# A change to a kernel

A Trainium2 kernel in raw Bass. Each change is traced through the code before it is run; then its result is given, and at the end why.

## The inputs

From the reference program:

~~~python
kernel_name = 'mk_dlrm_tower_d1_rec_r8_4e8bcf'
~~~

The reference program's inputs, by name, type and shape:

~~~text
r_gnn_feature: float32 [512, 128]
ids: int32 [512, 33]
tbl_0: float32 [1250, 128]
tbl_1: float32 [12500, 128]
tbl_2: float32 [1000, 128]
tbl_3: float32 [12500, 128]
tbl_4: float32 [1000, 128]
tbl_5: float32 [12500, 128]
tbl_6: float32 [1000, 128]
tbl_7: float32 [12500, 128]
tbl_8: float32 [125000, 128]
tbl_9: float32 [12500, 128]
tbl_10: float32 [1250, 128]
tbl_11: float32 [1000, 128]
tbl_12: float32 [1000, 128]
tbl_13: float32 [12500, 128]
tbl_14: float32 [1250, 128]
tbl_15: float32 [12500, 128]
tbl_16: float32 [1000, 128]
tbl_17: float32 [1250, 128]
tbl_18: float32 [12500, 128]
tbl_19: float32 [1250, 128]
tbl_20: float32 [1000, 128]
tbl_21: float32 [1000, 128]
tbl_22: float32 [1000, 128]
tbl_23: float32 [1000, 128]
tbl_24: float32 [1250, 128]
tbl_25: float32 [1250, 128]
tbl_26: float32 [1250, 128]
tbl_27: float32 [1250, 128]
tbl_28: float32 [1000, 128]
tbl_29: float32 [1250, 128]
tbl_30: float32 [1000, 128]
tbl_31: float32 [1250, 128]
tbl_32: float32 [1000, 128]
W_top1: float32 [384, 512]
b_top1: float32 [512]
W_top2: float32 [512, 256]
b_top2: float32 [256]
W_top3: float32 [256, 1]
L0_rec_attn_W: float32 [128, 128]
L0_rec_attn_b: float32 [128]
~~~

## The kernel

This version passes the check below. Lines that stand in the diff are not repeated here, as marked.

~~~python
from contextlib import ExitStack
import numpy as np
import concourse.bass as bass
from concourse import mybir
BATCH = 512
FIELDS = 33
DIM = 128
TILE = 128
TILES = BATCH // TILE
SHIFTS = FIELDS // 2
PAIRS = SHIFTS * FIELDS
WIDE = FIELDS + SHIFTS
QUAD = 4
QUADS = TILE // QUAD
BODIES = QUADS // 2
DIRECT = 6
SPLIT = SHIFTS - DIRECT
DCOLS = DIRECT * FIELDS
SCOLS = SPLIT * FIELDS
HALF = PAIRS // 2
BANK = 512
# ... lines 22 to 27 stand in the diff
XFIELDS = 4
PRO = 10
SIDE = 2 * GROUPS + 2
HID1 = 512
HID2 = 256
def field_attention_tower(nc, gnn, ids, tables, w1, b1, w2, b2, w3, attn_w, attn_b, out):
    f32 = mybir.dt.float32
    f32r = mybir.dt.float32r
    ALU = mybir.AluOpType
    ACT = mybir.ActivationFunctionType
    AX = mybir.AxisListType.X
    AP = bass.AP
    rows_dram = nc.dram_tensor("rows_scratch", (TILES, TILE, FIELDS * DIM), f32)
    square_dram = nc.dram_tensor("square_scratch", (TILES, TILE, SQUARE), f32)
    with ExitStack() as ctx:
        def sb(name, shape, dt=f32):
            return ctx.enter_context(nc.sbuf_tensor(name, shape, dt))
        def sem(name):
            return ctx.enter_context(nc.semaphore(name))
        ids_sb = sb("ids_sb", [128, TILES, FIELDS], mybir.dt.int32)
        rows = sb("rows", [128, FIELDS, DIM])
        stage = sb("stage", [128, XFIELDS * DIM])
        emb = [sb(f"emb{i}", [128, TILE * WIDE]) for i in range(3)]
        prod_d = sb("prod_d", [128, 2, QUAD * DCOLS])
        prod_s = sb("prod_s", [128, 2, QUAD * SCOLS])
        high = sb("high", [128, 2, QUAD * SCOLS], f32r)
        low = sb("low", [128, 2, QUAD * SCOLS], f32r)
        fm = sb("fm", [128, 2, QUAD * PAIRS])
        gnn_sb = sb("gnn_sb", [128, TILES, DIM])
        gT = sb("gT", [128, BATCH])
        diag = [sb(f"diag{i}", [128, QUADS * QUAD * 32]) for i in range(2)]
        pick = sb("pick", [128, 2, QUAD * 32])
        wn = sb("wn", [128, DIM])
        wT = sb("wT", [128, 128])
        w_hi = sb("w_hi", [128, 128], f32r)
        w_lo = sb("w_lo", [128, 128], f32r)
        ident = sb("ident", [128, 128])
        attn_b_sb = sb("attn_b_sb", [128, 1])
        scores = sb("scores", [128, PAIRS])
        expd = sb("expd", [128, PAIRS])
        neg_max = sb("neg_max", [128, 1])
        total = sb("total", [128, 1])
        inv_total = sb("inv_total", [128, 1])
        square = sb("square", [128, WIDE * FIELDS])
        folded = expd
        yrows = sb("yrows", [2 * FIELDS, YPAIRS, DIM])
        ymat = sb("ymat", [2 * FIELDS, YPAIRS, YCOLS])
        ytmp = sb("ytmp", [128, 2, YPAIRS * FIELDS])
        z_raw = sb("z_raw", [128, BATCH])
# ... lines 77 to 83 stand in the diff
        h2 = fm[:, :, :].rearrange("p a n -> p (a n)")[:, 4 * BATCH:6 * BATCH]
        y_sb = ytmp[0:1, :, :].rearrange("p h n -> p (h n)")[:, 0:BATCH]
        ps = ctx.enter_context(nc.psum_tensor("ps", [128, 4, BANK], f32))
        ps_sc = ctx.enter_context(nc.psum_tensor("ps_sc", [128, 2, BANK], f32))
        ps_y = ctx.enter_context(nc.psum_tensor("ps_y", [128, 2, BANK], f32))
        s_ids = sem("s_ids")
        s_wload = sem("s_wload")
        s_mlpload = sem("s_mlpload")
        s_ident = sem("s_ident")
        s_zero = sem("s_zero")
        s_field = [sem(f"s_field{i}") for i in range(9)]
        s_gather = sem("s_gather")
        s_rows_out = sem("s_rows_out")
        s_stage = sem("s_stage")
        s_emb = sem("s_emb")
        s_diag = sem("s_diag")
        s_pick = [sem("s_pick0"), sem("s_pick1")]
        s_split_w = sem("s_split_w")
        s_prod_d = sem("s_prod_d")
        s_prod_s = sem("s_prod_s")
        s_high = sem("s_high")
        s_low = sem("s_low")
        s_main = sem("s_main")
        s_relu = sem("s_relu")
        s_xpose = sem("s_xpose")
        s_copied = sem("s_copied")
        s_scores = sem("s_scores")
        s_sc_out = sem("s_sc_out")
        s_max = sem("s_max")
        s_exp = sem("s_exp")
        s_inv = sem("s_inv")
# ... lines 115 to 124 stand in the diff
        def segments():
            for t in range(TILES):
                for k, n in ((0, 1), (1, 1), (2, 1), (3, 1), (4, 1), (FIRST_SIDE, 1), (FIRST_SIDE + 1, 1), (FIRST_SIDE + 2, GROUPS - 2),
                             (LAST_SIDE, 1), (LAST_SIDE + 1, 1), (LAST_SIDE + 2, 1)):
                    yield t, k, n
        def run(eng, body):
            for t, k, n in segments():
                if n == 1:
                    body(t, k, k)
                else:
                    with eng.Fori(0, n) as i:
                        body(t, k + i, k)
        def wait(eng, s, v):
            if not isinstance(v, int) or v > 0:
                eng.wait_ge(s, v)
        def side_x(t, k0):
# ... lines 141 to 146 stand in the diff
            sp.dma_start(ids_sb[:, :, :], ids.rearrange("(t p) f -> p t f", p=128)).then_inc(s_ids, 16)
            sp.dma_start(wn[:, :], attn_w).then_inc(s_wload, 16)
            sp.dma_start(gnn_sb[:, :, :], gnn.rearrange("(t p) a -> p t a", p=128)).then_inc(s_wload, 16)
            sp.dma_start(attn_b_sb[:, :], attn_b.rearrange("(a o) -> a o", o=1)).then_inc(s_wload, 16)
            with nc.allow_non_contiguous_dma(reason="a few hundred words of biases and output weights"):
                sp.dma_start(w3_sb[:, :], w3.rearrange("(c p) o -> p (c o)", p=128)).then_inc(s_mlpload, 16)
                sp.dma_start(b1_sb[:, :], b1.rearrange("(c p) -> p c", p=128)).then_inc(s_mlpload, 16)
                sp.dma_start(b2_sb[:, :], b2.rearrange("(c p) -> p c", p=128)).then_inc(s_mlpload, 16)
            def pick_load(t, k, q):
                sp.wait_ge(s_diag, t + 1)
                wait(sp, s_scores, 2 * (BODIES * t + k) + q - 1)
                sp.dma_start(pick[:, q, :], diag[t % 2][:, bass.ds((2 * k + q) * 128, 128)]).then_inc(s_pick[q], 16)
            def side_loads(t, g):
                wait(sp, s_y, 2 * (GROUPS * t + g))
                for r in range(2):
                    lane = slice(FIELDS * r, FIELDS * (r + 1))
                    src = AP(tensor=rows_dram, offset=t * TILE * FIELDS * DIM + (16 * g + r) * FIELDS * DIM,
                             ap=[[DIM, FIELDS], [2 * FIELDS * DIM, YPAIRS], [1, DIM]])
                    sp.dma_start(yrows[lane, :, :], src).then_inc(s_ylo, 16)
                    src = AP(tensor=square_dram, offset=t * TILE * SQUARE + (16 * g + r) * SQUARE,
                             ap=[[FIELDS, FIELDS], [2 * SQUARE, YPAIRS], [1, FIELDS]])
                    sp.dma_start(ymat[lane, :, lane], src).then_inc(s_ylo, 16)
            def body(t, k, k0):
                pick_load(t, k, 0)
                pick_load(t, k, 1)
                if FIRST_SIDE - 1 <= k0 < LAST_SIDE and t < TILES - 1:
                    if k0 == FIRST_SIDE - 1:
                        sp.wait_ge(s_gather, 16 * FIELDS * (t + 1))
                    sp.wait_ge(s_xpose, PRO + SIDE * t + 2 * (k - FIRST_SIDE + 1))
                    if k0 == LAST_SIDE - 1:
                        sp.dma_start(stage[:, 0:DIM], rows[:, FIELDS - 1, :]).then_inc(s_stage, 16)
                    else:
                        sp.dma_start(stage[:, :], rows[:, bass.ds(XFIELDS * (k - FIRST_SIDE + 1), XFIELDS), :]
                                     .rearrange("p f d -> p (f d)")).then_inc(s_stage, 16)
                if FIRST_SIDE - 1 <= k0 < LAST_SIDE - 1 and t > 0:
                    if k0 == FIRST_SIDE - 1:
                        sp.wait_ge(s_rows_out, 16 * t)
                        sp.wait_ge(s_square_out, 32 * t)
                    side_loads(t - 1, k - FIRST_SIDE + 1)
            for t in range(TILES):
# ... lines 187 to 192 stand in the diff
                    sp.dma_start(w2_sb, w2.rearrange("(c p) n -> p c n", p=128)).then_inc(s_mlpload, 16)
                with sp.Fori(FIRST_SIDE, LAST_SIDE - 1) as k:
# ... lines 195 to 205 stand in the diff
        def _(pool):
            pool.memset(ident[:, :], 0.0).then_inc(s_ident, 1)
            pool.wait_ge(s_ident, 1)
            pool.affine_select(out=ident[:, :], in_=ident[:, :], compare_op=ALU.not_equal, fill=1.0,
                               base=0, pattern=[[-1, 128]], channel_multiplier=1).then_inc(s_ident, 1)
            def gather(t, f):
# ... lines 212 to 222 stand in the diff
            for i, s in enumerate(s_field):
                pool.wait_ge(s, 16 * min(XFIELDS, FIELDS - XFIELDS * i))
            pool.dma_start(rows_dram[0], rows[:, :, :].rearrange("p f d -> p (f d)")).then_inc(s_rows_out, 16)
            for t in range(1, TILES):
                pool.wait_ge(s_rows_out, 16 * t)
                if t == 1:
                    pool.wait_ge(s_xpose, PRO)
                else:
                    pool.wait_ge(s_stage, 16 * (GROUPS + 1) * (t - 1))
                for f in range(FIELDS):
                    gather(t, f).then_inc(s_gather, 16)
# ... lines 234 to 242 stand in the diff
            nc.vector.memset(diag[1][:, :], 0.0).then_inc(s_zero, 1)
            nc.vector.memset(square[:, :], 0.0).then_inc(s_zero, 1)
            nc.vector.memset(ymat[:, :, :], 0.0).then_inc(s_zero, 1)
            dve.wait_ge(s_split_w, 2)
            nc.vector.tensor_tensor(w_lo[:, :], wT[:, :], w_hi[:, :], ALU.subtract).then_inc(s_split_w, 1)
            def products(dst, t, k, q, first, count):
                e, row = emb[t % 3], TILE * WIDE
                at = (2 * k + q) * WIDE
                a = AP(tensor=e, offset=at, ap=[[row, 128], [32 * WIDE, QUAD], [0, count], [1, FIELDS]])
                b = AP(tensor=e, offset=at + first, ap=[[row, 128], [32 * WIDE, QUAD], [1, count], [1, FIELDS]])
                o = dst.rearrange("p (g s i) -> p g s i", g=QUAD, i=FIELDS)
                return nc.vector.tensor_tensor(o, a, b, ALU.mult)
            def low_half(n, q):
                wait(dve, s_prod_s, n + 1)
                wait(dve, s_high, n + 1)
                wait(dve, s_main, 3 * (n - 1))
                nc.vector.tensor_tensor(low[:, q, :], prod_s[:, q, :], high[:, q, :],
                                        ALU.subtract).then_inc(s_low, 1)
            def y_half(t, g, h):
                at = 2 * (GROUPS * t + g) + h
                dve.wait_ge(s_y, at + 1)
                wait(dve, s_z, at - 1)
                e = AP(tensor=emb[t % 3], offset=(16 * g + 8 * h) * WIDE,
                       ap=[[TILE * WIDE, 128], [WIDE, 8], [1, FIELDS]])
                nc.vector.tensor_tensor(ytmp[:, h, :].rearrange("p (b i) -> p b i", i=FIELDS), e,
                                        ps_y[:, h, 0:8 * FIELDS].rearrange("p (b i) -> p b i", i=FIELDS),
                                        ALU.mult).then_inc(s_ymul, 1)
                dve.wait_ge(s_ymul, at + 1)
                nc.vector.tensor_reduce(z_raw[:, bass.ds(TILE * t + 16 * g + 8 * h, 8)],
                                        ytmp[:, h, :].rearrange("p (b i) -> p b i", i=FIELDS),
                                        axis=AX, op=ALU.add).then_inc(s_z, 1)
            def softmax_max(t):
                dve.wait_ge(s_sc_out, t + 1)
                nc.vector.tensor_reduce(neg_max[:, :], scores[:, :], axis=AX, op=ALU.max,
                                        negate=True).then_inc(s_max, 1)
            def softmax_scale(t):
                dve.wait_ge(s_exp, t + 1)
                nc.vector.reciprocal(inv_total[:, :], total[:, :]).then_inc(s_inv, 1)
                dve.wait_ge(s_inv, t + 1)
                wait(dve, s_square_out, 32 * t)
                band = AP(tensor=square, offset=FIELDS,
                          ap=[[WIDE * FIELDS, 128], [FIELDS, SHIFTS], [FIELDS + 1, FIELDS]])
                nc.vector.tensor_scalar(band, expd[:, :].rearrange("p (s i) -> p s i", i=FIELDS),
                                        inv_total[:, 0:1], None, ALU.mult).then_inc(s_band, 1)
                dve.wait_ge(s_band, t + 1)
                nc.vector.tensor_tensor(folded[:, :], square[:, 0:SHIFTS * FIELDS],
                                        square[:, SQUARE:SQUARE + SHIFTS * FIELDS], ALU.add).then_inc(s_square, 1)
# ... lines 290 to 307 stand in the diff
            run(dve, body)
# ... lines 309 to 323 stand in the diff
            def make_diag(t, copied):
                act.wait_ge(s_copied, copied)
                if t >= 2:
                    for q in range(2):
                        act.wait_ge(s_pick[q], 16 * BODIES * (t - 1))
                dst = AP(tensor=diag[t % 2], offset=0, ap=[[QUADS * 128, 128], [129, QUADS], [32, QUAD]])
                src = AP(tensor=gT, offset=TILE * t, ap=[[BATCH, 128], [1, QUADS], [32, QUAD]])
                nc.scalar.activation(dst, src, ACT.Copy).then_inc(s_diag, 1)
            act.wait_ge(s_xpose, 1)
            nc.scalar.activation(wT[:, :], ps[:, 0, 0:128], ACT.Copy).then_inc(s_split_w, 1)
            nc.scalar.activation(gT[:, 0:TILE], ps[:, 0, 128:256], ACT.Copy).then_inc(s_copied, 1)
            act.wait_ge(s_split_w, 1)
            nc.scalar.activation(w_hi[:, :], wT[:, :], ACT.Copy).then_inc(s_split_w, 1)
            act.wait_ge(s_zero, 4)
            make_diag(0, 1)
# ... lines 339 to 346 stand in the diff
                if j == 0:
                    wait(act, s_scores, n - 1)
                if j == 0:
                    dst = AP(tensor=fm, offset=q * QUAD * PAIRS,
                             ap=[[2 * QUAD * PAIRS, 128], [2 * PAIRS, 2], [PAIRS, 2], [1, DCOLS]])
                    src = ps[:, 2 * slot:2 * slot + 2, 0:2 * DCOLS].rearrange("p c (g n) -> p c g n", g=2)
                else:
                    dst = AP(tensor=fm, offset=q * QUAD * PAIRS + 2 * (j - 1) * PAIRS + DCOLS,
                             ap=[[2 * QUAD * PAIRS, 128], [PAIRS, 2], [1, SCOLS]])
                    src = ps[:, 2 * slot:2 * slot + 2, 0:SCOLS]
                nc.scalar.activation(dst, src, ACT.Relu, bias=attn_b_sb[:, 0:1]).then_inc(s_relu, 1)
            def high_half(n, q):
                act.wait_ge(s_prod_s, n + 1)
                wait(act, s_main, 3 * (n - 1))
                wait(act, s_low, n - 1)
                nc.scalar.activation(high[:, q, :], prod_s[:, q, :], ACT.Copy).then_inc(s_high, 1)
            def scores_out(t):
                act.wait_ge(s_scores, QUADS * (t + 1))
                wait(act, s_exp, t)
                nc.scalar.activation(scores[:, :].rearrange("p (c n) -> p c n", c=2), ps_sc[:, :, 0:HALF],
                                     ACT.Copy).then_inc(s_sc_out, 1)
            def exponentials(t):
                act.wait_ge(s_max, t + 1)
# ... lines 370 to 400 stand in the diff
                if n == 1:
                    body(t, k, k, t if k else t - 1, (k - 1) % BODIES, (k - 1) % BODIES)
# ... lines 403 to 425 stand in the diff
            pe.wait_ge(s_wload, 48)
            nc.tensor.transpose(ps[:, 0, 0:128], wn[:, :], ident[:, :])
            nc.tensor.transpose(ps[:, 0, 128:256], gnn_sb[:, 0, :], ident[:, :]).then_inc(s_xpose, 1)
            for v in range(1, PRO):
                f, n = XFIELDS * (v - 1), min(XFIELDS, FIELDS - XFIELDS * (v - 1))
                pe.wait_ge(s_field[v - 1], 16 * n)
                if v >= 2:
                    pe.wait_ge(s_copied, v - 1)
                for c in range(n):
                    last = nc.tensor.transpose(ps[:, 2 * (v % 2), c * TILE:(c + 1) * TILE],
# ... lines 436 to 463 stand in the diff
                                                    prod_d[:, q, c * 2 * DCOLS:(c + 1) * 2 * DCOLS],
                                                    start=True, stop=True)
                    else:
                        for a, (w, p) in enumerate(((w_hi, high), (w_hi, low), (w_lo, high))):
                            for c in range(2):
                                g = 2 * (j - 1) + c
                                last = nc.tensor.matmul(ps[:, 2 * slot + c, 0:SCOLS], w[:, :],
                                                        p[:, q, g * SCOLS:(g + 1) * SCOLS],
# ... lines 472 to 488 stand in the diff
                for c in range(2):
                    for g in range(QUAD):
                        last = nc.tensor.matmul(ps_sc[32 * g:32 * g + 32, c, 0:HALF],
                                                pick[:, q, 32 * g:32 * g + 32],
                                                fm[:, q, g * PAIRS + c * HALF:g * PAIRS + (c + 1) * HALF],
                                                start=first, stop=last_quad)
                last.then_inc(s_scores, 1)
            def y_multiply(t, g, h):
                at = 2 * (GROUPS * t + g) + h
                if h == 0:
                    pe.wait_ge(s_ylo, 64 * (GROUPS * t + g + 1))
                wait(pe, s_ymul, at - 1)
                for m in range(YPAIRS // 2):
                    last = nc.tensor.matmul(ps_y[:, h, m * YCOLS:(m + 1) * YCOLS], yrows[:, YPAIRS // 2 * h + m, :],
                                            ymat[:, YPAIRS // 2 * h + m, :], start=True, stop=True)
                last.then_inc(s_y, 1)
# ... lines 505 to 547 stand in the diff
    from concourse import mybir as _mybir
    from concourse.bass_utils import run_bass_kernel_spmd as _run
    nc = _bacc.Bacc("TRN2", target_bir_lowering=False, num_devices=1)
    arrays, aps = {}, {}
    for name, value in inputs.items():
        a = _np.ascontiguousarray(value)
        arrays[f"in_{name}_dram"] = a
        aps[name] = nc.dram_tensor(f"in_{name}_dram", a.shape, _mybir.dt.from_np(a.dtype), kind="ExternalInput").ap()
    out = nc.dram_tensor("out_0_dram", (BATCH, 1), _mybir.dt.float32, kind="ExternalOutput").ap()
    field_attention_tower(nc, aps["r_gnn_feature"], aps["ids"], [aps[f"tbl_{f}"] for f in range(FIELDS)],
                          aps["W_top1"], aps["b_top1"], aps["W_top2"], aps["b_top2"], aps["W_top3"],
                          aps["L0_rec_attn_W"], aps["L0_rec_attn_b"], out)
    r = _run(nc, [arrays], core_ids=[0])
    return r.results[0]["out_0_dram"]
~~~

## The check

Each version is built for the chip and then run in the instruction-level simulator with its race detector on. The run must end, and the outputs must be finite and agree with the reference within bounds. A version can fail by a data race, a semaphore race, a deadlock, NaN or inf, wrong values, a read of memory that it has not written, or a refusal by the build. The simulator fills memory that was never written with NaN and refuses most reads of bytes that still belong to an earlier tile.

## Change 1, to the kernel above

~~~diff
--- before.py
+++ after.py
@@ -22,6 +22,8 @@
 GROUPS = 8
 YPAIRS = 8
 YCOLS = 2 * FIELDS
+TPAIRS = TILE // 4
+EARLY = BATCH - TILE
 SQUARE = FIELDS * FIELDS
 FIRST_SIDE = 5
 LAST_SIDE = FIRST_SIDE + GROUPS
@@ -77,7 +79,10 @@
         w3_sb = sb("w3_sb", [128, 2])
         b1_sb = sb("b1_sb", [128, 4])
         b2_sb = sb("b2_sb", [128, 2])
-        zT = scores[:, 0:BATCH]
+        tail_rows = [v[0:2 * FIELDS, 0:TPAIRS * DIM].rearrange("p (m d) -> p m d", d=DIM)
+                     for v in (rows[:, :, :].rearrange("p f d -> p (f d)"), emb[1])]
+        tail_mat = emb[2][0:2 * FIELDS, 0:2 * TPAIRS * YCOLS].rearrange("p (m i) -> p m i", i=YCOLS)
+        zT = emb[1][:, TPAIRS * DIM:TPAIRS * DIM + BATCH]
         w1_sb = diag[0][:, 0:3 * HID1].rearrange("p (c n) -> p c n", c=3)
         w2_sb = diag[0][:, 3 * HID1:3 * HID1 + 4 * HID2].rearrange("p (c n) -> p c n", c=4)
         h1 = fm[:, :, :].rearrange("p a n -> p (a n)")[:, 0:4 * BATCH]
@@ -115,10 +120,17 @@
         s_band = sem("s_band")
         s_square = sem("s_square")
         s_square_out = sem("s_square_out")
+        s_square_last = sem("s_square_last")
         s_ylo = sem("s_ylo")
         s_y = sem("s_y")
         s_ymul = sem("s_ymul")
         s_z = sem("s_z")
+        s_tail_rows = sem("s_tail_rows")
+        s_tail_zero = sem("s_tail_zero")
+        s_tail_mat = sem("s_tail_mat")
+        s_tail_y = sem("s_tail_y")
+        s_tail_ymul = sem("s_tail_ymul")
+        s_tail_z = sem("s_tail_z")
         s_mlp = sem("s_mlp")
         s_mlpact = sem("s_mlpact")
         s_out = sem("s_out")
@@ -141,6 +153,10 @@
             return t < TILES - 1 and FIRST_SIDE <= k0 <= LAST_SIDE
         def side_y(t, k0):
             return t > 0 and FIRST_SIDE <= k0 < LAST_SIDE
+        def store_square(eng, t, stored):
+            dst = square_dram[t]
+            eng.dma_start(dst[:, 0:SHIFTS * FIELDS], folded[:, :]).then_inc(stored, 16)
+            eng.dma_start(dst[:, SHIFTS * FIELDS:SQUARE], square[:, SHIFTS * FIELDS:SQUARE]).then_inc(stored, 16)
         block = ctx.enter_context(nc.Block())
         @block.sync
         def _(sp):
@@ -187,6 +203,14 @@
                 for k in range(FIRST_SIDE):
                     body(t, k, k)
                 if t == TILES - 1:
+                    sp.wait_ge(s_rows_out, 16 * TILES)
+                    sp.wait_ge(s_stage, 16 * (GROUPS + 1) * (TILES - 1))
+                    sp.wait_ge(s_z, 2 * GROUPS * (TILES - 2))
+                    for h in range(2):
+                        for r in range(2):
+                            src = AP(tensor=rows_dram, offset=(t * TILE + 2 * TPAIRS * h + r) * FIELDS * DIM,
+                                     ap=[[DIM, FIELDS], [2 * FIELDS * DIM, TPAIRS], [1, DIM]])
+                            sp.dma_start(tail_rows[h][FIELDS * r:FIELDS * (r + 1), :, :], src).then_inc(s_tail_rows, 16)
                     for q in range(2):
                         sp.wait_ge(s_pick[q], 16 * BODIES * t)
                     sp.dma_start(w1_sb, w1.rearrange("(c p) n -> p c n", p=128)).then_inc(s_mlpload, 16)
@@ -195,11 +219,17 @@
                     body(t, k, FIRST_SIDE)
                 for k in range(LAST_SIDE - 1, BODIES):
                     body(t, k, k)
-            sp.wait_ge(s_rows_out, 16 * TILES)
-            sp.wait_ge(s_square_out, 32 * TILES)
-            with sp.Fori(0, GROUPS) as g:
-                side_loads(TILES - 1, g)
-            sp.wait_ge(s_mlpact, 8)
+            t = TILES - 1
+            sp.wait_ge(s_square, TILES)
+            store_square(sp, t, s_square_last)
+            sp.wait_ge(s_square_last, 32)
+            sp.wait_ge(s_tail_zero, 1)
+            for r in range(2):
+                lane = slice(FIELDS * r, FIELDS * (r + 1))
+                src = AP(tensor=square_dram, offset=(t * TILE + r) * SQUARE,
+                         ap=[[FIELDS, FIELDS], [2 * SQUARE, 2 * TPAIRS], [1, FIELDS]])
+                sp.dma_start(tail_mat[lane, :, lane], src).then_inc(s_tail_mat, 16)
+            sp.wait_ge(s_mlpact, 16)
             sp.dma_start(out.rearrange("b o -> o b"), y_sb).then_inc(s_out, 16)
             sp.wait_ge(s_out, 16)
         @block.gpsimd
@@ -212,11 +242,6 @@
                 return pool.indirect_dma_start(
                     out=rows[:, f, :], out_offset=None, in_=tables[f],
                     in_offset=bass.IndirectOffsetOnAxis(ap=ids_sb[:, t, f:f + 1], axis=0))
-            def store_square(t):
-                pool.wait_ge(s_square, t + 1)
-                dst = square_dram[t].rearrange("b (j i) -> b (j i)", i=FIELDS)
-                pool.dma_start(dst[:, 0:SHIFTS * FIELDS], folded[:, :]).then_inc(s_square_out, 16)
-                pool.dma_start(dst[:, SHIFTS * FIELDS:], square[:, SHIFTS * FIELDS:SQUARE]).then_inc(s_square_out, 16)
             pool.wait_ge(s_ids, 16)
             for f in range(FIELDS):
                 gather(0, f).then_inc(s_field[f // XFIELDS], 16)
@@ -234,9 +259,12 @@
                 pool.wait_ge(s_gather, 16 * FIELDS * t)
                 pool.dma_start(rows_dram[t], rows[:, :, :].rearrange("p f d -> p (f d)")).then_inc(s_rows_out, 16)
                 if t >= 2:
-                    store_square(t - 2)
-            store_square(TILES - 2)
-            store_square(TILES - 1)
+                    pool.wait_ge(s_square, t - 1)
+                    store_square(pool, t - 2, s_square_out)
+            pool.wait_ge(s_square, TILES - 1)
+            store_square(pool, TILES - 2, s_square_out)
+            pool.wait_ge(s_z, 2 * GROUPS * (TILES - 1))
+            pool.memset(tail_mat, 0.0).then_inc(s_tail_zero, 1)
         @block.vector
         def _(dve):
             nc.vector.memset(diag[0][:, :], 0.0).then_inc(s_zero, 1)
@@ -290,18 +318,22 @@
             def body(t, k, k0):
                 if k0 == 0:
                     dve.wait_ge(s_emb, t + 1)
+                    if t == 0:
+                        dve.wait_ge(s_copied, PRO)
                 if t > 0 and k0 == 2:
                     softmax_max(t - 1)
                 if t > 0 and k0 == 3:
                     softmax_scale(t - 1)
                 for q in range(2):
                     n = 2 * (BODIES * t + k) + q
+                    if t == 0 and k0 == 0 and q == 0:
+                        products(prod_d[:, q, :], t, k, q, 1, DIRECT).then_inc(s_prod_d, 1)
                     wait(dve, s_low, n - 1)
                     products(prod_s[:, q, :], t, k, q, DIRECT + 1, SPLIT).then_inc(s_prod_s, 1)
                     if t > 0 or k0 > 0 or q > 0:
                         low_half(n - 1, 1 - q)
-                    wait(dve, s_main, 3 * (n - 2) + 1)
-                    products(prod_d[:, q, :], t, k, q, 1, DIRECT).then_inc(s_prod_d, 1)
+                        wait(dve, s_main, 3 * (n - 2) + 1)
+                        products(prod_d[:, q, :], t, k, q, 1, DIRECT).then_inc(s_prod_d, 1)
                     if t > 0 and FIRST_SIDE < k0 <= LAST_SIDE:
                         y_half(t - 1, k - FIRST_SIDE - 1, q)
             dve.wait_ge(s_zero, 4)
@@ -309,15 +341,26 @@
             low_half(2 * BODIES * TILES - 1, 1)
             softmax_max(TILES - 1)
             softmax_scale(TILES - 1)
-            with dve.Fori(0, GROUPS) as g:
-                y_half(TILES - 1, g, 0)
-                y_half(TILES - 1, g, 1)
+            for g in range(GROUPS):
+                bank = (ps_y, ps_sc)[g % 2]
+                dve.wait_ge(s_tail_y, g + 1)
+                wait(dve, s_z, 2 * GROUPS * (TILES - 1))
+                e = AP(tensor=emb[(TILES - 1) % 3], offset=16 * g * WIDE,
+                       ap=[[TILE * WIDE, 128], [8 * WIDE, 2], [WIDE, 8], [1, FIELDS]])
+                wait(dve, s_tail_z, g)
+                nc.vector.tensor_tensor(ytmp[:, :, :].rearrange("p h (b i) -> p h b i", i=FIELDS), e,
+                                        bank[:, :, 0:8 * FIELDS].rearrange("p h (b i) -> p h b i", i=FIELDS),
+                                        ALU.mult).then_inc(s_tail_ymul, 1)
+                dve.wait_ge(s_tail_ymul, g + 1)
+                nc.vector.tensor_reduce(z_raw[:, EARLY + 16 * g:EARLY + 16 * (g + 1)],
+                                        ytmp[:, :, :].rearrange("p h (b i) -> p (h b) i", i=FIELDS),
+                                        axis=AX, op=ALU.add).then_inc(s_tail_z, 1)
         @block.scalar
         def _(act):
             def emb_copy(e, f, n, src):
                 dst = AP(tensor=e, offset=f, ap=[[TILE * WIDE, 128], [1, n], [WIDE, TILE]])
-                return nc.scalar.activation(dst, src.rearrange("p (f b) -> p f b", b=TILE), ACT.Copy)
-            def emb_finish(t, copied):
+                return nc.scalar.activation(dst, src, ACT.Copy)
+            def emb_repeat(t, copied):
                 act.wait_ge(s_copied, copied)
                 v = emb[t % 3][:, :].rearrange("p (b f) -> p b f", f=WIDE)
                 nc.scalar.activation(v[:, :, FIELDS:WIDE], v[:, :, 0:SHIFTS], ACT.Copy).then_inc(s_emb, 1)
@@ -339,8 +382,10 @@
             for v in range(1, PRO):
                 f, n = XFIELDS * (v - 1), min(XFIELDS, FIELDS - XFIELDS * (v - 1))
                 act.wait_ge(s_xpose, v + 1)
-                emb_copy(emb[0], f, n, ps[:, 2 * (v % 2), 0:n * TILE]).then_inc(s_copied, 1)
-            emb_finish(0, PRO)
+                emb_copy(emb[0], f, n, ps[:, 2 * (v % 2), 0:n * TILE].rearrange("p (f b) -> p f b", b=TILE))\
+                    .then_inc(s_copied, 1)
+                if f + n == SHIFTS:
+                    emb_repeat(0, v + 1)
             act.wait_ge(s_wload, 48)
             def relu(n, q, j, slot):
                 act.wait_ge(s_main, 3 * n + j + 1)
@@ -370,31 +415,37 @@
                 wait(act, s_square_out, 32 * t)
                 nc.scalar.activation(expd[:, :], scores[:, :], ACT.Exp, bias=neg_max[:, 0:1],
                                      accum_out=total[:, 0:1]).then_inc(s_exp, 1)
-            def drain_quad(t, k, k0, q):
+            def drain_start(t, k, q):
                 n = 2 * (BODIES * t + k) + q
-                x = side_x(t, k0)
-                for j in range(3):
-                    relu(n, q, j, j % 2 if x else (3 * q + j) % 2)
-                if x:
+                relu(n, q, 0, (3 * q) % 2)
+                relu(n, q, 1, (3 * q + 1) % 2)
+            def drain_end(t, k, k0, q):
+                n = 2 * (BODIES * t + k) + q
+                slot = q % 2
+                relu(n, q, 2, slot)
+                if side_x(t, k0):
                     v = PRO + SIDE * t + 2 * (k - FIRST_SIDE) + q
                     act.wait_ge(s_xpose, v + 1)
                     if k0 < LAST_SIDE:
                         emb_copy(emb[(t + 1) % 3], XFIELDS * (k - FIRST_SIDE) + 2 * q, 2,
-                                 ps[:, 2, 0:2 * TILE]).then_inc(s_copied, 1)
+                                 ps[:, 2 * slot:2 * slot + 2, SCOLS:SCOLS + TILE]).then_inc(s_copied, 1)
                     elif q == 0:
-                        emb_copy(emb[(t + 1) % 3], FIELDS - 1, 1, ps[:, 2, 0:TILE]).then_inc(s_copied, 1)
-                        emb_finish(t + 1, v + 1)
+                        emb_copy(emb[(t + 1) % 3], FIELDS - 1, 1,
+                                 ps[:, 2 * slot:2 * slot + 1, SCOLS:SCOLS + TILE]).then_inc(s_copied, 1)
+                        emb_repeat(t + 1, v + 1)
                     else:
-                        nc.scalar.activation(gT[:, TILE * (t + 1):TILE * (t + 2)], ps[:, 2, 0:TILE],
-                                             ACT.Copy).then_inc(s_copied, 1)
+                        nc.scalar.activation(gT[:, TILE * (t + 1):TILE * (t + 2)],
+                                             ps[:, 2 * slot, SCOLS:SCOLS + TILE], ACT.Copy).then_inc(s_copied, 1)
                         make_diag(t + 1, v + 1)
             def body(t, k, k0, dt, dk, dk0):
                 for q in range(2):
                     if dt >= 0:
-                        drain_quad(dt, dk, dk0, q)
+                        drain_start(dt, dk, q)
                     if q == 0 and t > 0 and k0 == 1:
                         scores_out(t - 1)
                     high_half(2 * (BODIES * t + k) + q, q)
+                    if dt >= 0:
+                        drain_end(dt, dk, dk0, q)
                 if t > 0 and k0 == 2:
                     exponentials(t - 1)
             for t, k, n in segments():
@@ -403,23 +454,36 @@
                 else:
                     with act.Fori(0, n) as i:
                         body(t, k + i, k, t, k - 1 + i, k - 1)
-            drain_quad(TILES - 1, BODIES - 1, BODIES - 1, 0)
-            drain_quad(TILES - 1, BODIES - 1, BODIES - 1, 1)
+            for q in range(2):
+                drain_start(TILES - 1, BODIES - 1, q)
+                drain_end(TILES - 1, BODIES - 1, BODIES - 1, q)
             scores_out(TILES - 1)
+            act.wait_ge(s_mlpload, 80)
+            act.wait_ge(s_z, 2 * GROUPS * (TILES - 1))
+            nc.scalar.activation(zT[:, 0:EARLY], z_raw[:, 0:EARLY], ACT.Copy, scale=100.0).then_inc(s_mlpact, 1)
             exponentials(TILES - 1)
-            act.wait_ge(s_z, 2 * GROUPS * TILES)
-            nc.scalar.activation(zT[:, :], z_raw[:, :], ACT.Copy, scale=100.0).then_inc(s_mlpact, 1)
-            act.wait_ge(s_mlpload, 80)
-            for m in range(4):
-                act.wait_ge(s_mlp, m + 1)
-                nc.scalar.activation(h1[:, m * BATCH:(m + 1) * BATCH], ps[:, m, :], ACT.Relu,
-                                     bias=b1_sb[:, m:m + 1]).then_inc(s_mlpact, 1)
-            for m in range(2):
-                act.wait_ge(s_mlp, 5 + m)
-                nc.scalar.activation(h2[:, m * BATCH:(m + 1) * BATCH], ps_sc[:, m, :], ACT.Relu,
-                                     bias=b2_sb[:, m:m + 1]).then_inc(s_mlpact, 1)
+            def hidden1(c0, n, done, bank):
+                for m in range(4):
+                    act.wait_ge(s_mlp, done + m + 1)
+                    nc.scalar.activation(h1[:, m * BATCH + c0:m * BATCH + c0 + n], bank(m), ACT.Relu,
+                                         bias=b1_sb[:, m:m + 1]).then_inc(s_mlpact, 1)
+            def hidden2(c0, n, done, bank):
+                for m in range(2):
+                    act.wait_ge(s_mlp, done + m + 1)
+                    nc.scalar.activation(h2[:, m * BATCH + c0:m * BATCH + c0 + n], bank(m), ACT.Relu,
+                                         bias=b2_sb[:, m:m + 1]).then_inc(s_mlpact, 1)
+            hidden1(0, EARLY, 0, lambda m: ps[:, m, 0:EARLY])
+            hidden2(0, EARLY, 4, lambda m: ps[:, m, 0:EARLY])
             act.wait_ge(s_mlp, 7)
-            nc.scalar.activation(y_sb, ps_y[0:1, 0, :], ACT.Copy).then_inc(s_mlpact, 1)
+            act.wait_ge(s_tail_z, GROUPS)
+            nc.scalar.activation(zT[:, EARLY:BATCH], z_raw[:, EARLY:BATCH], ACT.Copy, scale=100.0).then_inc(s_mlpact, 1)
+            nc.scalar.activation(y_sb[:, 0:EARLY], ps[0:1, 2, 0:EARLY], ACT.Copy).then_inc(s_mlpact, 1)
+            act.wait_ge(s_mlp, 11)
+            hidden1(EARLY, TILE, 7, lambda m: ps[:, 3, m * TILE:(m + 1) * TILE])
+            act.wait_ge(s_mlp, 13)
+            hidden2(EARLY, TILE, 11, lambda m: ps[:, 0, m * TILE:(m + 1) * TILE])
+            act.wait_ge(s_mlp, 14)
+            nc.scalar.activation(y_sb[:, EARLY:BATCH], ps[0:1, 1, 0:TILE], ACT.Copy).then_inc(s_mlpact, 1)
         @block.tensor
         def _(pe):
             pe.wait_ge(s_ident, 2)
@@ -436,28 +500,21 @@
                                                rows[:, f + c, :], ident[:, :])
                 last.then_inc(s_xpose, 1)
             pe.wait_ge(s_split_w, 3)
-            def multiply(t, k, k0, q):
+            def multiply(t, k, k0, q, steps):
                 n = 2 * (BODIES * t + k) + q
-                x = side_x(t, k0)
-                for j in range(3):
+                for j in steps:
                     m = 3 * n + j
-                    slot = j % 2 if x else (3 * q + j) % 2
+                    slot = (3 * q + j) % 2
                     if j == 0:
                         pe.wait_ge(s_prod_d, n + 1)
                     if j == 1:
                         pe.wait_ge(s_low, n + 1)
-                    if x and j == 0:
-                        pe.wait_ge(s_relu, m)
-                    elif x and j == 1:
-                        pe.wait_ge(s_relu, m - 1)
+                    if j < 2 and t == 0 and k0 == 0 and q == 0:
+                        pe.wait_ge(s_copied, PRO)
+                    elif j < 2 or not side_x(t, k0):
+                        wait(pe, s_relu, m - 1)
+                    if j == 1 and t < TILES - 1 and FIRST_SIDE <= k0 <= LAST_SIDE + 1 and (q == 0 or k0 <= LAST_SIDE):
                         pe.wait_ge(s_copied, PRO + SIDE * t + 2 * (k - FIRST_SIDE) + q)
-                    elif k0 == LAST_SIDE + 1 and t < TILES - 1 and q == 0 and j < 2:
-                        pe.wait_ge(s_relu, m if j == 0 else m - 1)
-                        pe.wait_ge(s_copied, PRO + SIDE * (t + 1))
-                    elif t == 0 and k0 == 0 and q == 0 and j < 2:
-                        pe.wait_ge(s_copied, PRO)
-                    else:
-                        pe.wait_ge(s_relu, m - 1)
                     if j == 0:
                         for c in range(2):
                             last = nc.tensor.matmul(ps[:, 2 * slot + c, 0:2 * DCOLS], wT[:, :],
@@ -472,17 +529,18 @@
                                                         start=(a == 0), stop=(a == 2))
                     last.then_inc(s_main, 1)
             def transposes(t, k, k0, q):
-                pe.wait_ge(s_relu, 3 * (2 * (BODIES * t + k) + q) + 2)
+                slot = q % 2
+                pe.wait_ge(s_relu, 3 * (2 * (BODIES * t + k) + q) + 1)
                 if q == 0:
                     pe.wait_ge(s_stage, 16 * ((GROUPS + 1) * t + k - FIRST_SIDE + 1))
                 if k0 < LAST_SIDE:
                     for c in range(2):
-                        last = nc.tensor.transpose(ps[:, 2, c * TILE:(c + 1) * TILE],
+                        last = nc.tensor.transpose(ps[:, 2 * slot + c, SCOLS:SCOLS + TILE],
                                                    stage[:, (2 * q + c) * DIM:(2 * q + c + 1) * DIM], ident[:, :])
                 elif q == 0:
-                    last = nc.tensor.transpose(ps[:, 2, 0:TILE], stage[:, 0:DIM], ident[:, :])
+                    last = nc.tensor.transpose(ps[:, 2 * slot, SCOLS:SCOLS + TILE], stage[:, 0:DIM], ident[:, :])
                 else:
-                    last = nc.tensor.transpose(ps[:, 2, 0:TILE], gnn_sb[:, t + 1, :], ident[:, :])
+                    last = nc.tensor.transpose(ps[:, 2 * slot, SCOLS:SCOLS + TILE], gnn_sb[:, t + 1, :], ident[:, :])
                 last.then_inc(s_xpose, 1)
             def score(n, q, first, last_quad):
                 pe.wait_ge(s_relu, 3 * n + 3)
@@ -505,43 +563,66 @@
             def body(t, k, k0):
                 for q in range(2):
                     n = 2 * (BODIES * t + k) + q
-                    multiply(t, k, k0, q)
-                    if side_x(t, k0):
-                        transposes(t, k, k0, q)
+                    multiply(t, k, k0, q, (0, 1))
                     if t > 0 or k0 > 0 or q > 0:
                         pe.wait_ge(s_pick[1 - q], 16 * (BODIES * t + k + q))
                         first = k0 == 0 and q == 1
                         if first and t > 0:
                             pe.wait_ge(s_sc_out, t)
                         score(n - 1, 1 - q, first, k0 == 0 and q == 0)
+                    if side_x(t, k0):
+                        transposes(t, k, k0, q)
+                    multiply(t, k, k0, q, (2,))
                     if side_y(t, k0):
                         y_multiply(t - 1, k - FIRST_SIDE, q)
             run(pe, body)
             pe.wait_ge(s_pick[1], 16 * BODIES * TILES)
             score(2 * BODIES * TILES - 1, 1, False, True)
-            with pe.Fori(0, GROUPS) as g:
-                y_multiply(TILES - 1, g, 0)
-                y_multiply(TILES - 1, g, 1)
+            def layer1(c0, n, bank):
+                for m in range(4):
+                    for c, rhs in enumerate((gT, zT, gT)):
+                        last = nc.tensor.matmul(bank(m), w1_sb[:, c, m * 128:(m + 1) * 128], rhs[:, c0:c0 + n],
+                                                start=(c == 0), stop=(c == 2))
+                    last.then_inc(s_mlp, 1)
+            def layer2(m, c0, n, bank):
+                for c in range(4):
+                    last = nc.tensor.matmul(bank(m), w2_sb[:, c, m * 128:(m + 1) * 128],
+                                            h1[:, c * BATCH + c0:c * BATCH + c0 + n], start=(c == 0), stop=(c == 3))
+                last.then_inc(s_mlp, 1)
+            def layer3(c0, n, bank):
+                for c in range(2):
+                    last = nc.tensor.matmul(bank, w3_sb[:, c:c + 1], h2[:, c * BATCH + c0:c * BATCH + c0 + n],
+                                            start=(c == 0), stop=(c == 1))
+                last.then_inc(s_mlp, 1)
             pe.wait_ge(s_mlpload, 80)
             pe.wait_ge(s_mlpact, 1)
-            for m in range(4):
-                for c, rhs in enumerate((gT, zT, gT)):
-                    last = nc.tensor.matmul(ps[:, m, :], w1_sb[:, c, m * 128:(m + 1) * 128], rhs[:, :],
-                                            start=(c == 0), stop=(c == 2))
-                last.then_inc(s_mlp, 1)
+            pe.wait_ge(s_relu, 3 * QUADS * TILES)
+            layer1(0, EARLY, lambda m: ps[:, m, 0:EARLY])
+            pe.wait_ge(s_tail_rows, 64)
+            pe.wait_ge(s_tail_mat, 32)
+            pe.wait_ge(s_sc_out, TILES)
+            for g in range(GROUPS):
+                bank = (ps_y, ps_sc)[g % 2]
+                wait(pe, s_tail_ymul, g - 1)
+                for m in range(YPAIRS):
+                    at = YPAIRS * g + m
+                    c, h = m % (YPAIRS // 2), m // (YPAIRS // 2)
+                    last = nc.tensor.matmul(bank[:, h, c * YCOLS:(c + 1) * YCOLS],
+                                            tail_rows[at // TPAIRS][:, at % TPAIRS, :], tail_mat[:, at, :],
+                                            start=True, stop=True)
+                last.then_inc(s_tail_y, 1)
+                if g in (2, 4):
+                    pe.wait_ge(s_mlpact, 5)
+                    layer2((g - 2) // 2, 0, EARLY, lambda m: ps[:, m, 0:EARLY])
+            pe.wait_ge(s_mlpact, 7)
+            layer3(0, EARLY, ps[0:1, 2, 0:EARLY])
+            pe.wait_ge(s_mlpact, 8)
+            layer1(EARLY, TILE, lambda m: ps[:, 3, m * TILE:(m + 1) * TILE])
+            pe.wait_ge(s_mlpact, 13)
             for m in range(2):
-                pe.wait_ge(s_sc_out, TILES)
-                for c in range(4):
-                    pe.wait_ge(s_mlpact, 2 + c)
-                    last = nc.tensor.matmul(ps_sc[:, m, :], w2_sb[:, c, m * 128:(m + 1) * 128],
-                                            h1[:, c * BATCH:(c + 1) * BATCH], start=(c == 0), stop=(c == 3))
-                last.then_inc(s_mlp, 1)
-            pe.wait_ge(s_ymul, 2 * GROUPS * TILES)
-            for c in range(2):
-                pe.wait_ge(s_mlpact, 6 + c)
-                last = nc.tensor.matmul(ps_y[0:1, 0, :], w3_sb[:, c:c + 1], h2[:, c * BATCH:(c + 1) * BATCH],
-                                        start=(c == 0), stop=(c == 1))
-            last.then_inc(s_mlp, 1)
+                layer2(m, EARLY, TILE, lambda m: ps[:, 0, m * TILE:(m + 1) * TILE])
+            pe.wait_ge(s_mlpact, 15)
+            layer3(EARLY, TILE, ps[0:1, 1, 0:TILE])
 def kernel(**inputs):
     import numpy as _np
     import concourse.bacc as _bacc
~~~

### Trace

1. Hunks in order.
- Constants: TPAIRS=32, EARLY=384.
- Views: `tail_rows` on rows and emb[1], `tail_mat` on emb[2], `zT` moved from scores to emb[1].
- Semaphores: s_square_last and six s_tail_*. `store_square` becomes shared.
- SP: loads tail rows in tile 3, stores the last square, fills tail_mat, waits s_mlpact 16.
- Pool: stores squares 0..2, then zeroes tail_mat.
- DVE: prod_d first for quad 0, waits s_copied; tail loop over ps_y/ps_sc.
- ACT: drain split around high_half; `emb_repeat` early; MLP split 384+128.
- PE: step 2 moved after score and transposes; transposes at columns SCOLS; new tail.

2. Sizes. rows holds 33*128=4224 columns per partition and tail_rows[0] takes 4096. An emb buffer holds 128*49=6272: tail_rows[1] takes 0:4096 and zT 4096:4608, disjoint. tail_mat takes 64*66=4224. All views fit inside old tensors, so SBUF does not grow.

3. PSUM columns. SCOLS=10*33=330, and 330+128=458, below 512, so transposes stay in a bank. Slots from `(3 * q + j) % 2`: q=0 gives 0,1,0; q=1 gives 1,0,1. Transposes use slot q, the slot of steps 0 and 2. Can they hit undrained step 0 data (columns 0:396)? `pe.wait_ge(s_relu, 3 * (2 * (BODIES * t + k) + q) + 1)` counts relu j=0 of this quad as done. ACT may then be reading j=1, in the other slot's banks.

4. Step 2 follows with start=True on columns 0:330 of that bank. The Trainium skill's PSUM page states that a first_mm clears bits and not data, so finished transposes at 330:458 survive. ACT reads the bank only after s_main 3n+3, behind both on PE, whose matmuls complete in program order according to the TensorE page.

5. Is the slot overwritten before emb_copy reads it? Quad n's slot is next written by step 1 of n+1, which waits `PRO + SIDE * t + 2 * (k - FIRST_SIDE) + q`. For t=0, k=5, q=0 the copy takes s_copied to 11; k=5, q=1 waits 11. For k=6, q=0 the wait is 12, the copy of k=5, q=1. After k=13, q=1 the count is 28; k0=14, q=0 waits 10+2*9=28. In the middle, k=9, q=1 waits 19, set by k=9, q=0. Step 0 of n+1 uses the other slot, drained by s_relu 3n+2. The banks are never shared by PE and ACT.

6. Does the split drain deadlock? ACT order: start(n-1), high(n+1), end(n-1), start(n), high(n+2), end(n). high(n+1) needs s_main 3n, so step 2 of n-1, which needs relu j=0 of n-1 (in start(n-1)), and score(n-2), which needs end(n-2). Both precede. It also needs prod_s(n+1) and low(n-1); low(n-1) needs high(n-1), which is earlier. Step 1 of n waits s_relu 3n, end(n-1), which precedes start(n). No cycle.

7. scores_out(t-1) sits between start(n0) and high(n0+2). It needs score(n0-1), issued in PE's quad n0 before step 2, after end(n0-1) at ACT k=0, q=1. PE's next score waits s_sc_out t. This chain moves forward too.

8. SP loops: the stage load at k waits the transposes of k, after pick loads for k. pick_load(k,1) needs score(2k-1), in PE's quad 2k and now ahead of its transposes. PE at k+1 needs only that stage load. Side loads at k=4+g wait for y of g-1, done at PE k=4+g. Closed.

9. First quad. DVE waits s_emb 1, but emb_repeat(0) now runs at v=4 (12+4=16=SHIFTS) with s_copied 5, before fields 16..32 exist. Would products read unwritten bytes? `dve.wait_ge(s_copied, PRO)` waits for 1+9=10, every copy. prod_d is incremented once for n=0, since the later call sits under the `if`.

10. Tail rows write rows and emb[1] in tile 3. The last rows readers are the stage loads (s_stage 16*9*3) and the last store (s_rows_out 64), both waited. Tile 3 itself lives in emb[0], so emb[1] is not refilled. Nothing SP awaits there depends on later SP work.

11. tail_mat overwrites emb[2], last read by y_half(2); Pool waits s_z 48, then zeroes. SP waits s_tail_zero and s_square_last 32 before reading the DRAM square back. That store waits s_square 4, after s_band. softmax_scale(3) wants s_square_out 96, which Pool's three stores provide.

12. Indexing: pair `at` covers batch 2*at+r. tail_rows[h] starts at row 64h+r with step 2; tail_mat uses t*128+r, step 2. Group g has at=8g+m, giving bank h=m//4 and column c*66+33r+i, batch 16g+8h+2c+r. DVE's `[8 * WIDE, 2], [WIDE, 8]` matches, as does the z_raw range.

13. Tail banks. g=0 writes ps_y: s_mlpact 1 follows s_z 48, so its old readers ended. g=1 writes ps_sc behind s_sc_out 4. g=2 waits s_tail_ymul 1, g=7 waits 6: the reader of group g-2. ytmp is guarded by `wait(dve, s_tail_z, g)` and, for the reduction, by s_tail_ymul.

14. MLP counts. s_mlpact: zT 1, hidden1 2..5, hidden2 6..7, late zT 8, early y 9, late hidden 10..13 and 14..15, y 16. s_mlp: layer1 1..4, layer2 5..6, layer3 7, late 8..11, 12..13, 14. Every wait agrees. Does ACT read bank 3 while layer1 still writes it in four pieces? `act.wait_ge(s_mlp, 11)` precedes, and 13 guards bank 0 likewise. Early y reads bank 2 while PE writes bank 3. Layer3 late uses bank 1, read out by count 7.

15. Overlays: y_sb lies in ytmp, and ACT waits s_tail_z 8 before writing. h1 and h2 lie in fm, and s_mlp rises only after the last score on PE. layer1 waits s_relu 384, so ps is drained. ACT waits s_mlpload 80 before biases. gT columns were awaited by PE at s_copied 64.

16. Tail deadlock: PE waits tail_mat, SP waits s_square 4, DVE waits s_exp 4, and ACT runs exponentials(3) before hidden1, needing only s_max. Later PE waits of 5 at g=2 and g=4 need only layer1. It ends.

17. Forecast: no fault found. The riskiest new access is the transposes sharing banks with step 2, closed by the s_relu 3n+1 wait and the step 1 s_copied wait. The version is expected to pass.

Verdict before the run: it passes the check (chance of passing: 88 in 100).

### Result

The version passed the check.

## Why change 1 passed

A near version failed with a data race:

~~~text
PsumBankConflict: PSUM bank conflict (core 0): Activation READ(ps) and the earlier PE WRITE(ps) both use PSUM bank 3, partitions 0-31, and nothing orders them: the earlier instruction is PE instruction #3243 and engine Activation is only synchronized with PE instructions through #3234.
Prior Instruction I-6802 :  PE Matmult out=[dt.float32@ps_set+1920:[[2048, 128], [1, 128]]] in=[dt.float32@gT_set+384:[[512, 128], [1, 128]], dt.float32@diag0_set+1408:[[4096, 128], [1, 128]]] start_tensor_calc=False stop_tensor_calc=True tile_size=(128, 128) tile_position=(0, 0)  update:S[s_mlp]++1
[cut]
~~~

From that version to this one:

~~~diff
--- before.py
+++ after.py
@@ -479,5 +479,7 @@
             nc.scalar.activation(zT[:, EARLY:BATCH], z_raw[:, EARLY:BATCH], ACT.Copy, scale=100.0).then_inc(s_mlpact, 1)
             nc.scalar.activation(y_sb[:, 0:EARLY], ps[0:1, 2, 0:EARLY], ACT.Copy).then_inc(s_mlpact, 1)
+            act.wait_ge(s_mlp, 11)
             hidden1(EARLY, TILE, 7, lambda m: ps[:, 3, m * TILE:(m + 1) * TILE])
+            act.wait_ge(s_mlp, 13)
             hidden2(EARLY, TILE, 11, lambda m: ps[:, 0, m * TILE:(m + 1) * TILE])
             act.wait_ge(s_mlp, 14)
~~~

The easiest place to break is the late MLP piece. `layer1(EARLY, TILE, lambda m: ps[:, 3, m * TILE:(m + 1) * TILE])` puts four groups of three matmuls into one bank with no wait between them. Inside `hidden1` the first wait is `done + m + 1`, which is 8, so it orders ACT after group 0 only. The added `act.wait_ge(s_mlp, 11)` holds ACT until all four groups are done.

The near version lacks that line. Its message names PE instruction #3243, out at ps+1920 = 3*512+384, so bank 3, group 3, the matmul that increments `s_mlp`. ACT was synchronized through #3234, nine matmuls earlier, which is the end of group 0. The reader is therefore likely the first late `hidden1` activation.

Deciding rule: disjoint columns do not help. The message counts bank and partitions, and the Trainium skill's PSUM page says that two engines on one bank and 32-partition quadrant at once collide.

`act.wait_ge(s_mlp, 13)` does the same in bank 0 for `hidden2`, whose two groups raise `s_mlp` to 12 and 13. A version lacking only that wait: not run.

On a chip. No chip run of this version is shown, and a pass in the simulator leaves that open.

The trace in hindsight. The forecast was right. Step 14 decided it: it asked whether ACT reads bank 3 during the four pieces and closed it with `act.wait_ge(s_mlp, 11)`, the line the near version lacks. Its counts 8..11, 12..13 and 14 recount correctly.

Step 16 is false in "needing only s_max": `exponentials` also has `wait(act, s_square_out, 32 * t)`, 96 for tile 3. Pool's three stores supply 3*32 = 96, the last waiting only `s_square` 3, so no cycle follows.

Step 8 is false in "PE at k+1 needs only that stage load": the score at k+1, q=1 also waits `s_pick[0]` for pick_load(k+1, 0), and for t > 0 `y_multiply` waits `s_ylo` for the side loads issued at k. That pick load waits for score(2k), which PE issues at k, q=1, so the conclusion stands.

Step 17 ranked the shared transposes riskiest, while the near version's run broke at the bank of step 14. The pass settles, for the simulator, the doubts on the split drain, the tail overlays and the transposes at columns 330:458.

To carry over. When several matmul groups are packed into one PSUM bank and quadrant with no wait between them and another engine drains them, check that its first read waits for the last group written there, not only for the group it reads.
